# A change to a kernel

A Trainium2 kernel in raw Bass for eight cores. Each change is traced through the code before it is run; then its result is given, and at the end why.

## The inputs

From the reference program:

~~~python
kernel_name = 'mk_prb_d1_jaxref_2048_b23f8f'
def setup_inputs(seed: int = 0):
    np.random.seed(seed)
    _w = jnp.asarray
    def _L0_attn_setup():
        import jax, jax.numpy as jnp
        import numpy as np
        B, T, HID = (2, 2048, 2048)
        H, KV, D = (32, 8, 64)
        G = H // KV
        WINDOW = 256
        THETA = 10000.0
        def _rotate_half(u):
            u1, u2 = (u[..., :D // 2], u[..., D // 2:])
            return jnp.concatenate([-u2, u1], axis=-1)
        key = jax.random.key(seed)
        ks = jax.random.split(key, 10)
        s_in = 1.0 / np.sqrt(HID)
        s_o = 1.0 / np.sqrt(H * D)
        return {'x': jax.random.normal(ks[0], (B, T, HID), jnp.float32), 'Wq': jax.random.normal(ks[1], (HID, H * D), jnp.float32) * s_in, 'bq': jax.random.normal(ks[2], (H * D,), jnp.float32) * 0.01, 'Wk': jax.random.normal(ks[3], (HID, KV * D), jnp.float32) * s_in, 'bk': jax.random.normal(ks[4], (KV * D,), jnp.float32) * 0.01, 'Wv': jax.random.normal(ks[5], (HID, KV * D), jnp.float32) * s_in, 'bv': jax.random.normal(ks[6], (KV * D,), jnp.float32) * 0.01, 'Wo': jax.random.normal(ks[7], (H * D, HID), jnp.float32) * s_o, 'bo': jax.random.normal(ks[8], (HID,), jnp.float32) * 0.01, 'sinks': jax.random.normal(ks[9], (H,), jnp.float32) * 0.1}
    _L0_attn_in = _L0_attn_setup()
    def _L0_ffn_setup():
        import jax, jax.numpy as jnp
        import numpy as np
        EPS = 1e-05
        def _quant_weight(w):
            scale = jnp.mean(jnp.abs(w)) + EPS
            wq = jnp.clip(jnp.round(w / scale), -1.0, 1.0)
            return (wq, scale)
        def _quant_act(x):
            s = jnp.max(jnp.abs(x), axis=-1, keepdims=True) / 127.0 + EPS
            xq = jnp.clip(jnp.round(x / s), -128.0, 127.0)
            return (xq, s)
        def _qlinear(x, w):
            wq, ws = _quant_weight(w)
            xq, xs = _quant_act(x)
            y = jnp.einsum('bsi,oi->bso', xq, wq)
            return y * xs * ws
        key = jax.random.key(seed)
        k1, k2, k3, k4 = jax.random.split(key, 4)
        H, I = (2048, 8192)
        x = jax.random.normal(k1, (4, 4096, H), dtype=jnp.float32)
        w_gate = jax.random.normal(k2, (I, H), dtype=jnp.float32) * (1.0 / np.sqrt(H))
        w_up = jax.random.normal(k3, (I, H), dtype=jnp.float32) * (1.0 / np.sqrt(H))
        w_down = jax.random.normal(k4, (H, I), dtype=jnp.float32) * (1.0 / np.sqrt(I))
        return {'x': x, 'w_gate': w_gate, 'w_up': w_up, 'w_down': w_down}
    _L0_ffn_in = _L0_ffn_setup()
    _d = {
        "L0_attn_x": _L0_attn_in["x"],
        "L0_attn_Wq": _L0_attn_in["Wq"],
        "L0_attn_bq": _L0_attn_in["bq"],
        "L0_attn_Wk": _L0_attn_in["Wk"],
        "L0_attn_bk": _L0_attn_in["bk"],
        "L0_attn_Wv": _L0_attn_in["Wv"],
        "L0_attn_bv": _L0_attn_in["bv"],
        "L0_attn_Wo": _L0_attn_in["Wo"],
        "L0_attn_bo": _L0_attn_in["bo"],
        "L0_attn_sinks": _L0_attn_in["sinks"],
        "L0_ffn_w_gate": _L0_ffn_in["w_gate"],
        "L0_ffn_w_up": _L0_ffn_in["w_up"],
        "L0_ffn_w_down": _L0_ffn_in["w_down"],
    }
    _x0 = _d["L0_attn_x"]
    _d["L0_attn_x"] = jax.random.normal(jax.random.fold_in(jax.random.key(seed), 1), (8, 2048, 2048), dtype=_x0.dtype)
    del _x0
    return _d
~~~

## The kernel

This version passes the check below. Parts that the changes do not touch are left out, as marked.

~~~python
import numpy as np
import ml_dtypes
import concourse.bass as bass
import concourse.mybir as mybir
from concourse.bass_utils import run_bass_kernel_spmd
from contextlib import ExitStack
F32 = mybir.dt.float32
BF16 = mybir.dt.bfloat16
F8 = mybir.dt.float8e4
AX = mybir.AxisListType.X
AF = mybir.ActivationFunctionType
OP = mybir.AluOpType
C23 = 12582912.0
NEG = -1.0e30
E = 2048; HD = 2048; KVD = 512; D = 64; H = 32; NKV = 8; GQ = 4; II = 8192
# ... lines 16 to 41 left out
def build_nc(T):
    c = Ctx()
    c.T = T
    c.TCN = T // 128
# ... lines 46 to 52 left out
    c.x_d = din("x", [T, E])
# ... lines 54 to 66 left out
    c.xnh_d = scrd("xnh_sp", [2, 128, 8192], BF16)
    c.xnl_d = scrd("xnl_sp", [2, 128, 8192], BF16)
# ... lines 69 to 74 left out
    def gsb(name, shape, dt):
        return c.ges.enter_context(nc.sbuf_tensor(name, shape, dt))
    c.sem = lambda name: c.ges.enter_context(nc.semaphore(name))
    class DQ:
        def __init__(self, name, nslots):
            self.sems = [c.sem(f"{name}{i}") for i in range(nslots)]
            self.tot = [0] * nslots
        def inc(self, inst, slot=0):
            inst.then_inc(self.sems[slot], 16)
            self.tot[slot] += 16
            return (slot, self.tot[slot])
        def wait(self, eng, mark):
            eng.wait_ge(self.sems[mark[0]], mark[1])
# ... lines 88 to 90 left out
    c.idb_t = gsb("idb_t", [128, 128], BF16)
# ... lines 92 to 98 left out
    c.phz = c.sem("phz")
# ... lines 100 to 106 left out
def _attn(c):
    nc, blk, T, TCN = c.nc, c.blk, c.T, c.TCN
    cur = [(nc.sbuf_base + 31) // 32 * 32]
    def at(name, shape, dt, nbytes, off=None):
        if off is None:
            off = cur[0]
            cur[0] += (nbytes + 31) // 32 * 32
        return nc.alloc_sbuf_tensor_at(name, shape, dt, offset=off)
    xnh = at("xnh", [128, 2 * 8192], BF16, 32768)
    xnl = at("xnl", [128, 2 * 8192], BF16, 32768)
# ... lines 117 to 129 left out
    wL = [at(f"wL{i}", [128, 2048], BF16, 4096) for i in range(2)]
    qs = [at(f"qs{i}", [128, 512], F32, 2048) for i in range(2)]
    rb = [at(f"rb{i}", [128, 512], F32, 2048) for i in range(2)]
    rt2 = at("rt2", [128, 512], F32, 2048)
# ... lines 134 to 141 stand in the diff
    xn = [at(f"xn{i}", [128, E], F32, 8192) for i in range(2)]
    xhb = [at(f"xhb{i}", [128, E], BF16, 4096) for i in range(2)]
    xlb = [at(f"xlb{i}", [128, E], BF16, 4096) for i in range(2)]
    xqb = at("xqb", [128, E], BF16, 4096)
    stx = [at(f"stx{i}", [128, E], BF16, 4096) for i in range(2)]
    sth = at("sth", [128, E], BF16, 4096, o_kv[1])
    stl = at("stl", [128, E], BF16, 4096, o_kv[1] + 4096)
# ... lines 149 to 160 left out
    pln = [es1.enter_context(nc.psum_tensor(f"pln{i}", [128, 1024], BF16))
# ... lines 162 to 166 left out
    pP = psm("pP", [128, 1024])
    pf = [psm("pfq0", [128, 512]), psm("pfq1", [128, 512])]
    qC = c.DQ("qC", 1); qX = c.DQ("qX", 3); qW = c.DQ("qW", 2)
    qXs = c.DQ("qXs", 2); qNs = c.DQ("qNs", 2); qXr = c.DQ("qXr", 2)
# ... lines 171 to 178 stand in the diff
    s_hi = c.sem("s_hi"); v_fin = c.sem("v_fin"); p_car = c.sem("p_car")
    t_s = c.sem("t_s"); v_mx = c.sem("v_mx"); s_ex = c.sem("s_ex")
    v_rc = c.sem("v_rc"); p_nm = c.sem("p_nm"); t_t = c.sem("t_t")
    s_ph = c.sem("s_ph"); v_pl = c.sem("v_pl"); t_av = c.sem("t_av")
    s_oh = c.sem("s_oh"); v_ol = c.sem("v_ol")
    v_z1 = c.sem("v_z1"); s_z1 = c.sem("s_z1")
    mk = {}
# ... lines 186 to 211 left out
    NPRE = len(jobs)
# ... lines 213 to 256 left out
    for j, (h, kind, i, ch) in enumerate(jobs):
# ... lines 258 to 260 left out
    widx = {w: n for n, w in enumerate(wblk)}
# ... lines 262 to 268 left out
    def unit(U):
        h, r = U // 128, U % 128
        b, tl = r // 8, r % 8
        t = 8 * h + tl
# ... lines 273 to 287 stand in the diff
                if i >= 2:
                    eng.wait_ge(v_wl, i - 1)
                mk["w", i] = qW.inc(eng.dma_start(
                    out=wst[i % 2][:],
                    in_=c.wqkv_d[w_src(n), :, hf * 1024:(hf + 1) * 1024]), i % 2)
        def load_trig(h, ch):
            qT.inc(eng.dma_start(out=cosT[:, ch * 512:(ch + 1) * 512],
                                 in_=c.cos_d[:, (2 * h + ch) * 512:
                                             (2 * h + ch + 1) * 512]), ch)
# ... lines 297 to 329 stand in the diff
        def load_z(n):
            if n >= 2:
                m = n - 2
# ... lines 333 to 336 left out
            src = (c.wg_d, c.wu_d)[n // 64][(n % 64) // 2, :,
                                            (n % 2) * 2048:(n % 2 + 1) * 2048]
            mk["z", n] = qZ.inc(eng.dma_start(out=wsb[n % 2][:], in_=src), n % 2)
        load_w(6)
        for G in range(0, NG):
            for n in wsplit.get(G - 1, []):
                if n + 1 < NW:
                    load_w(n + 1)
            for j in jend.get(G - 1, []):
                h, kind, i, ch = jobs[j]
# ... lines 347 to 351 left out
            for j in jend.get(G - 3, []):
                h, kind, i, ch = jobs[j]
# ... lines 354 to 357 left out
            if U is not None and U % 4 == 3:
                h, b, tl, t, nk = unit(U)
# ... lines 360 to 368 left out
            if U is not None and U >= 128:
# ... lines 370 to 372 left out
                elif U - 128 + 1 < 128:
                    load_z(U - 128 + 1)
    @blk.vector
    def _(eng):
        nown = [0]
        def done(ins):
            nown[0] += 1
            ins.then_inc(v_own, 1)
        def own():
            eng.wait_ge(v_own, nown[0])
        eng.memset(c.eps_t[:], 1e-5)
        qC.wait(eng, mk["consts"])
# ... lines 385 to 405 stand in the diff
                              op1=OP.mult).then_inc(v_xn, 1)
            eng.wait_ge(v_xn, t + 1)
            done(eng.tensor_reduce(out=mv[:, 4:5], in_=xn[t % 2][:], axis=AX, op=OP.max,
                                   apply_absolute_value=True))
            own()
            done(eng.tensor_scalar(out=c.xs_all[:, t:t + 1], in0=mv[:, 4:5],
                                   scalar1=1.0 / 127.0, scalar2=1e-5, op0=OP.mult,
# ... lines 413 to 435 stand in the diff
                sc = 0.125 if wblk[n][1] == "Q" else 1.0
                sl = slice(hf * 1024, (hf + 1) * 1024)
                eng.wait_ge(s_wh, i + 1)
                eng.scalar_tensor_tensor(out=wL[n % 2][:, sl], in0=wst[i % 2][:],
                                         scalar=sc, in1=wH[n % 2][:, sl], op0=OP.mult,
                                         op1=OP.subtract, reverse1=False).then_inc(v_wl, 1)
        def rot(j):
            h, kind, i, ch = jobs[j]
            if kind == "V":
                eng.wait_ge(t_job, j + 1)
                if j >= 2:
                    eng.wait_ge(s_hi, j - 1)
                    eng.wait_ge(v_fin, j - 1)
                bsl = bvB[:, i * 128:(i + 1) * 128].unsqueeze(1).broadcast_to([128, 4, 128])
                eng.tensor_tensor(out=rb[j % 2][:].rearrange("p (t x) -> p t x", t=4),
                                  in0=pf[j % 2][:].rearrange("p (t x) -> p t x", t=4),
                                  in1=bsl, op=OP.add).then_inc(v_r, 1)
                eng.wait_ge(v_r, j + 1)
                eng.memset(smt[0][:, 7:8], 0.0).then_inc(v_jf, 1)
                return
            k = qk_idx[j]
            eng.wait_ge(t_rt, k + 1)
            qT.wait(eng, mk["trig", h, ch])
            if j >= 1:
                eng.wait_ge(v_r, j)
            eng.tensor_tensor(out=rt2[:], in0=pf[j % 2][:],
                              in1=sinT[:, ch * 512:(ch + 1) * 512],
                              op=OP.mult).then_inc(v_jf, 1)
            eng.wait_ge(v_jf, j + 1)
            eng.wait_ge(p_cos, k + 1)
            eng.tensor_tensor(out=rb[j % 2][:], in0=rb[j % 2][:], in1=rt2[:],
                              op=OP.add).then_inc(v_r, 1)
        def job_out(j):
            h, kind, i, ch = jobs[j]
            if kind == "Q":
                hi, lo = qH[i % 2], qL[i % 2]
            elif kind == "K":
                hi, lo = kH[i % 2], kL[i % 2]
            else:
                hi, lo = vH[i % 2], vL[i % 2]
            sl = slice(ch * 512, (ch + 1) * 512)
            eng.wait_ge(s_hi, j + 1)
# ... lines 478 to 502 stand in the diff
            eng.wait_ge(s_ph, U + 1)
            eng.tensor_tensor(
                out=ptL[U % 2][:].rearrange("p (h x) -> p h x", h=2)[:, :, c0:384],
# ... lines 506 to 508 left out
        def row_max(U):
            h, b, tl, t, nk = unit(U)
# ... lines 511 to 513 left out
            if tl < 2:
# ... lines 515 to 534 left out
        for G in range(-1, NG):
            pu, ns = prev_u(G), next_s(G)
# ... lines 537 to 545 left out
            for j in jend.get(G - 2, []):
                job_out(j)
            for n in wsplit.get(G, []):
                w_lo(n)
            if ns is not None and G in G_PRE:
                row_max(ns)
                recips(ns)
            U = unit_of(G)
            if U is not None and U >= 128 and U % 2 == 1:
                n = U - 128
                qZ.wait(eng, mk["z", n])
                eng.tensor_reduce(out=c.wsum[:, n:n + 1], in_=wsb[n % 2][:], axis=AX,
                                  op=OP.add, apply_absolute_value=True).then_inc(v_z1, 1)
        for k in range(2):
            qO.wait(eng, mk["o", NU // 4 - 2 + k])
        eng.memset(c.dum[:, 1:2], 0.0).then_inc(c.phz, 1)
    @blk.scalar
    def _(eng):
# ... lines 564 to 603 stand in the diff
            for hf in range(2):
                i = 2 * n + hf
                sc = 0.125 if wblk[n][1] == "Q" else 1.0
                qW.wait(eng, mk["w", i])
                eng.activation(out=wH[n % 2][:, hf * 1024:(hf + 1) * 1024],
                               in_=wst[i % 2][:], func=AF.Copy, bias=0.0,
                               scale=sc).then_inc(s_wh, 1)
        def q_in(j):
            h, kind, i, ch = jobs[j]
            if kind == "V":
                return
            k = qk_idx[j]
            bias = c.bq_t[:, i:i + 1] if kind == "Q" else c.bk_t[:, i:i + 1]
            eng.wait_ge(t_job, j + 1)
            if j >= 2 and j - 2 in qk_idx:
                eng.wait_ge(t_rt, qk_idx[j - 2] + 1)
                eng.wait_ge(p_cos, qk_idx[j - 2] + 1)
            eng.activation(out=qs[j % 2][:], in_=pf[j % 2][:], func=AF.Identity,
                           bias=bias, scale=1.0).then_inc(s_qs, 1)
        def job_hi(j):
            h, kind, i, ch = jobs[j]
            sl = slice(ch * 512, (ch + 1) * 512)
            eng.wait_ge(v_r, j + 1)
            if kind == "Q":
                hi = qH[i % 2]
                n = 128 * h + 8 * (i - 1)
                if n > 0:
                    eng.wait_ge(t_s, n)
            else:
                hi = (kH if kind == "K" else vH)[i % 2]
                if h == 0 and i == 1:
                    for r in range(2):
                        qNs.wait(eng, mk["ns", TCN - 1, r])
                n = 128 * h + 32 * (i - 1)
                if n > 0:
                    eng.wait_ge(t_s if kind == "K" else t_av, n)
                if h == 1 or i >= 2:
                    eng.wait_ge(p_car, min(i - 1, 4) if h == 0 else 4)
# ... lines 642 to 669 stand in the diff
            eng.wait_ge(t_t, U + 1)
            if U >= 2:
                eng.wait_ge(t_av, U - 1)
            eng.activation(
                out=ptH[U % 2][:].rearrange("p (h x) -> p h x", h=2)[:, :, c0:384],
                in_=pP[:].rearrange("p (h x) -> p h x", h=2)[:, :, c0:384],
                func=AF.Copy, bias=0.0, scale=1.0).then_inc(s_ph, 1)
        def exps(U):
            h, b, tl, t, nk = unit(U)
# ... lines 679 to 682 left out
            for hd in range(2):
                eng.activation(out=pb[U % 2][:, hd * 392 + c0:hd * 392 + 385],
                               in_=pS[U % 2][:, hd * 512 + c0:hd * 512 + 385],
                               func=AF.Exp, bias=smt[U % 2][:, hd:hd + 1], scale=1.0,
                               accum_out=smt[U % 2][:, 2 + hd:3 + hd]).then_inc(s_ex, 1)
        def o_hi(U):
            k = (U // 4) % 2
            eng.wait_ge(t_av, U + 1)
            if U >= 8 and U % 4 == 0:
                qO.wait(eng, mk["o", U // 4 - 2])
            eng.activation(out=oH[k][:, (U % 4) * 128:(U % 4 + 1) * 128],
                           in_=pP[:, 0:128],
                           func=AF.Copy, bias=0.0, scale=1.0).then_inc(s_oh, 1)
        for G in range(-1, NG):
            pu, ns = prev_u(G), next_s(G)
# ... lines 698 to 705 left out
            for j in jend.get(G - 1, []):
                job_hi(j)
            for n in wsplit.get(G, []):
                w_hi(n)
            if ns is not None and G in G_PRE:
                exps(ns)
            U = unit_of(G)
            if U is not None and U >= 128 and U % 2 == 0:
                n = U - 128
                qZ.wait(eng, mk["z", n])
                eng.activation(out=wsb[n % 2][:], in_=wsb[n % 2][:], func=AF.Abs,
                               bias=0.0, scale=1.0,
                               accum_out=c.wsum[:, n:n + 1]).then_inc(s_z1, 1)
        eng.activation(out=c.dum[:, 0:1], in_=c.eps_t[:], func=AF.Copy, bias=0.0,
                       scale=0.0).then_inc(c.phz, 1)
    @blk.gpsimd
    def _(eng):
# ... lines 723 to 729 stand in the diff
            if j not in qk_idx:
                return
            h, kind, i, ch = jobs[j]
            eng.wait_ge(s_qs, qk_idx[j] + 1)
            if j >= 2:
                eng.wait_ge(s_hi, j - 1)
                eng.wait_ge(v_fin, j - 1)
            qT.wait(eng, mk["trig", h, ch])
            eng.tensor_tensor(out=rb[j % 2][:], in0=qs[j % 2][:],
                              in1=cosT[:, ch * 512:(ch + 1) * 512],
                              op=OP.mult).then_inc(p_cos, 1)
        def carry(j):
            h, kind, i, ch = jobs[j]
            if h != 0 or ch != 1 or kind == "Q":
# ... lines 744 to 749 left out
            for dst, src in pr:
                ins = eng.tensor_copy(out=dst[:, i * 256:(i + 1) * 256],
                                      in_=src[i % 2][:, 768:1024])
            if kind == "V":
                ins.then_inc(p_car, 1)
# ... lines 755 to 766 stand in the diff
            for hd in range(2):
                sl = slice(hd * 392 + c0, hd * 392 + 384)
                eng.wait_ge(v_rc, 2 * U + hd + 1)
                eng.tensor_scalar(out=pb[U % 2][:, sl], in0=pb[U % 2][:, sl],
                                  scalar1=smt[U % 2][:, 4 + hd:5 + hd], scalar2=None,
                                  op0=OP.mult).then_inc(p_nm, 1)
        for G in range(-1, NG):
            ns = next_s(G)
            if ns is not None and G not in G_PRE:
                norm(ns)
            for j in jend.get(G, []):
                cos_part(j)
            if ns is not None and G in G_PRE:
                norm(ns)
            if G == 0:
                for j in range(NPRE):
                    carry(j)
            for j in jend.get(G - 3, []):
                carry(j)
        eng.memset(c.dum[:, 2:3], 0.0).then_inc(c.phz, 1)
# ... lines 787 to 812 stand in the diff
                j = pend.pop(0)[0]
                eng.wait_ge(s_qs, qk_idx[j] + 1)
                eng.matmul(pf[j % 2][:], c.RT_t[:], qs[j % 2][:], start=True,
                           stop=True).then_inc(t_rt, 1)
        def job_begin(j):
            h, kind, i, ch = jobs[j]
            n = widx[h, kind, i]
            if ch == 0:
                eng.wait_ge(s_wh, 2 * n + 2)
                eng.wait_ge(v_wl, 2 * n + 2)
# ... lines 823 to 830 stand in the diff
            h, kind, i, ch = jobs[j]
            wi = widx[h, kind, i] % 2
            if kind == "V":
                tl, r = k // 48, k % 48
                kt, ps = r // 3, r % 3
                w = (wL if ps == 1 else wH)[wi][:, kt * 128:(kt + 1) * 128]
                o = ch * 8192 + kt * 512 + tl * 128
                x = (xnl if ps == 2 else xnh)[:, o:o + 128]
                return eng.matmul(pf[j % 2][:, tl * 128:(tl + 1) * 128], x, w,
# ... lines 840 to 842 left out
            o = ch * 8192 + kt * 512
            x = (xnl if ps == 1 else xnh)[:, o:o + 512]
            return eng.matmul(pf[j % 2][:], w, x, start=(k == 0), stop=(k == 47))
        state = [0, 0]
        def fill(ticks, stop_at):
            while ticks > 0 and state[0] < stop_at:
# ... lines 849 to 854 left out
                for k in range(state[1], state[1] + n):
                    ins = job_mm(j, k)
                ticks -= n * per
                state[1] += n
                if state[1] == tot:
                    ins.then_inc(t_job, 1)
# ... lines 861 to 865 left out
            rope()
            for p in pend:
                p[1] -= 1
# ... lines 869 to 887 stand in the diff
            c0 = (3 - nk) * 128
            need = jpos[h, "Q", b, tl // 4]
# ... lines 890 to 897 stand in the diff
                eng.wait_ge(s_ex, 2 * (U - 2) + 2)
            for ps in range(3):
                for hd in range(2):
                    rows = slice(hd * 64, hd * 64 + 64)
                    q = (qL if ps == 2 else qH)[b % 2][rows, tl * 128:(tl + 1) * 128]
# ... lines 903 to 905 left out
                    st = ps == 0
                    if h == 1 and tl < 2:
                        w = 256 - tl * 128
                        eng.matmul(pS[U % 2][:, o:o + w], q,
                                   kc[rows, g * 256 + tl * 128:(g + 1) * 256],
                                   start=st, stop=False)
# ... lines 912 to 917 left out
            for hd in range(2):
# ... lines 919 to 922 left out
                ins = eng.matmul(pS[U % 2][:, o + 256:o + 384], c.idb_t[:],
                                 mask2[:, 128:256], start=False, stop=True)
            ins.then_inc(t_s, 1)
        def transp(U):
            h, b, tl, t, nk = unit(U)
            for hd in (1, 0):
# ... lines 929 to 931 left out
                for kc in range(3 - nk, 3):
                    ins = eng.transpose(
# ... lines 934 to 936 left out
            ins.then_inc(t_t, 1)
        def avs(U):
            h, b, tl, t, nk = unit(U)
            g = b // 4
            eng.wait_ge(v_fin, jpos[h, "V", g, tl // 4] + 1)
            eng.wait_ge(v_pl, U + 1)
            for kc in range(3 - nk, 3):
                for ps in range(3):
                    for hd in range(2):
# ... lines 946 to 953 left out
                        ins = eng.matmul(
# ... lines 955 to 958 left out
            ins.then_inc(t_av, 1)
        scores(0)
        for G in range(0, NG):
            pu, ns, U = prev_u(G), next_s(G), unit_of(G)
# ... lines 963 to 988 left out
def _wo(c):
    nc, blk, T, TCN = c.nc, c.blk, c.T, c.TCN
# ... lines 991 to 1005 left out
    s_wo = c.sem("s_wo"); v_wo = c.sem("v_wo"); t_y = c.sem("t_y")
    t_bo = c.sem("t_bo"); v_bo = c.sem("v_bo"); v_y0 = c.sem("v_y0"); v_ty = c.sem("v_ty")
    s_d = c.sem("s_d"); v_d = c.sem("v_d")
    mk = {}
    @blk.sync
    def _(eng):
# ... lines 1012 to 1042 left out
        eng.wait_ge(v_ty, TCN)
# ... lines 1044 to 1060 left out
    def _(eng):
        eng.wait_ge(c.phz, PB)
        q_b.wait(eng, mk["bo"])
        for eb in range(4):
            ins = eng.matmul(p15[1][:, eb * 512:(eb + 1) * 512], c.on1_t[:],
                             xb15[0:1, eb * 512:(eb + 1) * 512], start=True, stop=True)
        ins.then_inc(t_bo, 1)
        for t in range(TCN):
            pp = p15[t % 2]
            q_o.wait(eng, mk["o", t])
# ... lines 1071 to 1074 left out
            for hdc in range(16):
# ... lines 1076 to 1079 left out
                for eb in range(4):
# ... lines 1081 to 1085 left out
                    ins = eng.matmul(a, ll, wh, start=False, stop=(hdc == 15))
            ins.then_inc(t_y, 1)
        eng.wait_ge(v_y0, TCN)
        eng.transpose(p15[0][:, 0:128], c.idf_t[:], c.idf_t[:]).then_inc(c.phz, 1)
    @blk.vector
    def _(eng):
        eng.wait_ge(c.phz, PB)
        eng.wait_ge(t_bo, 1)
        eng.tensor_copy(out=bo_b[:], in_=p15[1][:]).then_inc(v_bo, 1)
# ... lines 1095 to 1099 left out
        for t in range(TCN):
            for n in (4 * t + 1, 4 * t + 3):
                q_d.wait(eng, mk["d", n])
# ... lines 1103 to 1106 left out
            if t >= 2:
                q_y.wait(eng, mk["y", t - 2])
            eng.tensor_tensor(out=ty[t % 2][:], in0=p15[t % 2][:], in1=bo_b[:],
                              op=OP.add).then_inc(v_y0, 1)
            q_x.wait(eng, mk["x", t])
            eng.wait_ge(v_y0, t + 1)
            eng.tensor_tensor(out=ty[t % 2][:], in0=ty[t % 2][:], in1=xb15[:],
                              op=OP.add).then_inc(v_ty, 1)
        q_y.wait(eng, mk["y", TCN - 2])
        q_y.wait(eng, mk["y", TCN - 1])
        eng.memset(c.dum[:, 1:2], 0.0).then_inc(c.phz, 1)
    @blk.scalar
    def _(eng):
        eng.wait_ge(c.phz, PB)
        for i in range(16):
            q_w.wait(eng, mk["w", i])
            eng.activation(out=woh_s[:, i * 2048:(i + 1) * 2048], in_=stg[i % 2][:],
                           func=AF.Copy, bias=0.0, scale=1.0).then_inc(s_wo, 1)
        for n in range(0, 64, 2):
            q_d.wait(eng, mk["d", n])
            eng.activation(out=stg[n % 2][:], in_=stg[n % 2][:], func=AF.Abs, bias=0.0,
                           scale=1.0,
                           accum_out=c.wsum[:, 128 + n:129 + n]).then_inc(s_d, 1)
        eng.activation(out=c.dum[:, 0:1], in_=c.eps_t[:], func=AF.Copy, bias=0.0,
                       scale=0.0).then_inc(c.phz, 1)
    es.close()
def _ffn(c):
    nc, blk, T, TCN, SCN = c.nc, c.blk, c.T, c.TCN, c.SCN
# ... lines 1135 to 1142 left out
    def at(name, shape, dt, nbytes, off=None):
        if off is None:
            off = cur[0]
            cur[0] += (nbytes + 31) // 32 * 32
        return nc.alloc_sbuf_tensor_at(name, shape, dt, offset=off)
# ... lines 1148 to 1182 left out
    v_sc = c.sem("v_sc"); t_sc = c.sem("t_sc")
    v_ts = c.sem("v_ts"); s_sg = c.sem("s_sg"); v_zq = c.sem("v_zq")
    t_u = c.sem("t_u"); v_g = c.sem("v_g"); s_si = c.sem("s_si")
    v_z = c.sem("v_z"); v_m = c.sem("v_m"); s_ab = c.sem("s_ab")
    t_rm = c.sem("t_rm"); v_rm = c.sem("v_rm"); v_bc = c.sem("v_bc")
    t_bc = c.sem("t_bc"); v_xb = c.sem("v_xb")
    t_k = c.sem("t_k"); t_zf = c.sem("t_zf"); v_y = c.sem("v_y")
    v_sm = c.sem("v_sm"); v_zt = c.sem("v_zt")
    mk = {}
# ... lines 1192 to 1196 left out
    def grp(k):
# ... lines 1198 to 1247 left out
    def _(eng):
        eng.wait_ge(c.phz, PB)
        def load(tile):
# ... lines 1251 to 1257 left out
            if tile[0] == "w":
                _, g, j = tile
                src = (c.wg_d, c.wu_d)[j % 2][g, :, (j // 2) * 1024:(j // 2 + 1) * 1024]
            elif tile[0] == "d":
                cb, kt = tile[1] // 32, 2 * (tile[1] % 32)
                src = c.wd_d[cb, :, kt * 512:(kt + 2) * 512]
            else:
                _, t, p = tile
                if t % 4 == 0 and p == 0:
                    for i in range(4):
                        q_zs.wait(eng, mk[("z", UL + t + i)])
                src = c.zt_d[t, :, p * 1024:(p + 1) * 1024]
# ... lines 1270 to 1294 left out
        for k in range(NK):
# ... lines 1296 to 1298 left out
            else:
                q_zs.wait(eng, mk[("z", NU - 4 + k)])
# ... lines 1301 to 1317 left out
        q_yo.wait(eng, mk[("o", NK - 2)])
        q_yo.wait(eng, mk[("o", NK - 1)])
    @blk.vector
    def _(eng):
        eng.wait_ge(c.phz, PB)
        nsm = [0]
        def done(ins):
            nsm[0] += 1
            ins.then_inc(v_sm, 1)
# ... lines 1327 to 1331 left out
        done(eng.tensor_reduce(out=smf[:, 0:3],
                               in_=c.wsum[:].rearrange("p (m x) -> p m x", m=3),
                               axis=AX, op=OP.add))
        self_wait()
        eng.tensor_copy(out=smf[:, 12:13], in_=smf[:, 0:1]).then_inc(v_sc, 1)
        eng.wait_ge(t_sc, 1)
        done(eng.tensor_scalar(out=smf[:, 3:6], in0=pT[:, 0:3],
                               scalar1=float(2.0 ** -24), scalar2=1e-5,
                               op0=OP.mult, op1=OP.add))
        self_wait()
        done(eng.reciprocal(out=smf[:, 6:9], in_=smf[:, 3:6]))
        done(eng.tensor_scalar(out=xsu[:], in0=c.xs_all[:], scalar1=smf[:, 4:5],
                               scalar2=None, op0=OP.mult))
        self_wait()
        done(eng.reciprocal(out=epsz[:], in_=xsu[:]))
        done(eng.tensor_scalar(out=xssw[:], in0=xsu[:], scalar1=smf[:, 5:6],
                               scalar2=None, op0=OP.mult))
        self_wait()
        done(eng.tensor_scalar(out=epsz[:], in0=epsz[:], scalar1=1e-5, scalar2=None,
                               op0=OP.mult))
        self_wait()
        eng.tensor_copy(out=smf[:, 13:14], in_=epsz[:, 0:1]).then_inc(v_sc, 1)
        def quant(tile):
            n = pos[tile]
            col = 8 if tile[0] == "d" else 6 + tile[2] % 2
            q_it.wait(eng, mk[tile])
            eng.tensor_scalar(out=ring[n % 4][:], in0=ring[n % 4][:],
                              scalar1=smf[:, col:col + 1], scalar2=C23,
                              op0=OP.mult, op1=OP.add).then_inc(v_ts, 1)
        def zquant(tile):
            n = pos[tile]
            _, t, p = tile
            q_it.wait(eng, mk[tile])
            sl = mB[:, t * 128:(t + 1) * 128].unsqueeze(1).broadcast_to([128, 8, 128])
            r3 = ring[n % 4][:].rearrange("p (k x) -> p k x", k=8)
            eng.tensor_tensor(out=r3, in0=r3, in1=sl, op=OP.mult).then_inc(v_zt, 1)
# ... lines 1368 to 1374 left out
            eng.tensor_scalar(out=zqT[t % 2][:, p * 1024:(p + 1) * 1024],
                              in0=ring[n % 4][:], scalar1=C23, scalar2=C23,
                              op0=OP.add, op1=OP.subtract).then_inc(v_zq, 1)
        for j in range(8):
            quant(("w", 0, j))
        def bcast(col4, i):
            if i >= 1:
                eng.wait_ge(t_bc, i)
            for j in range(4):
                ins = eng.tensor_scalar(out=bc[:, j * 128:(j + 1) * 128], in0=ones[:],
                                        scalar1=col4[:, j:j + 1], scalar2=None,
                                        op0=OP.mult)
                if j == 3:
                    ins.then_inc(v_bc, 1)
        def bcast_out(dst, i):
            eng.wait_ge(t_bc, i + 1)
            eng.tensor_copy(out=dst, in_=pB[:]).then_inc(v_xb, 1)
# ... lines 1392 to 1395 left out
        def gate(u):
            g, s, b = unit(u)
            eng.wait_ge(t_u, u + 1)
            if u >= 4:
                eng.wait_ge(v_m, u - 3)
                q_zs.wait(eng, mk[("z", u - 4)])
            eng.tensor_tensor(out=za[u % 4][:], in0=pu6[2 * (u % 3)][:],
                              in1=xsB[:, s * 512:(s + 1) * 512],
                              op=OP.mult).then_inc(v_g, 1)
        def zmul(u):
            eng.wait_ge(s_si, u + 1)
            eng.tensor_tensor(out=za[u % 4][:], in0=za[u % 4][:],
                              in1=pu6[2 * (u % 3) + 1][:],
                              op=OP.mult).then_inc(v_z, 1)
# ... lines 1410 to 1417 left out
        def row_scale(s):
# ... lines 1419 to 1424 left out
            ins = eng.scalar_tensor_tensor(out=s2c[:, cs], in0=smf[:, 9:13],
# ... lines 1426 to 1483 left out
    def _(eng):
        eng.wait_ge(c.phz, PB)
        eng.wait_ge(v_sc, 2)
        def sign(tile):
            n = pos[tile]
            eng.wait_ge(v_ts, nsg[tile])
            if tile[0] == "w":
                _, g, j = tile
                o = ((g % 2) * 2 + j % 2) * 4096 + (j // 2) * 1024
                dst = w8[:, o:o + 1024]
                if g >= 2 and j == 0:
                    eng.wait_ge(t_u, min(8 * (g - 1), UL))
            else:
                i = tile[1]
                if i < 64:
                    dst = wdA[:, i * 1024:(i + 1) * 1024]
                else:
                    if i % 16 == 0:
                        eng.wait_ge(t_u, UL + 4 * ((i - 64) // 16 + 1))
                    dst = wdB[:, (i - 64) * 1024:(i - 63) * 1024]
            eng.activation(out=dst, in_=ring[n % 4][:], func=AF.Sign, bias=nC23[:],
                           scale=1.0, saturate=False).then_inc(s_sg, 1)
        def zabs(u):
            eng.wait_ge(v_z, u + 1)
            eng.activation(out=pu6[2 * (u % 3)][:], in_=za[u % 4][:], func=AF.Abs,
                           bias=0.0, scale=1.0).then_inc(s_ab, 1)
        for j in range(8):
            sign(("w", 0, j))
        for u in range(NU):
# ... lines 1513 to 1516 left out
            eng.activation(out=za[u % 4][:], in_=za[u % 4][:], func=AF.Silu, bias=0.0,
                           scale=smf[:, 3:4]).then_inc(s_si, 1)
# ... lines 1519 to 1653 left out
    xs = np.ascontiguousarray(np.asarray(L0_attn_x, np.float32))
# ... lines 1655 to 1660 left out
def kernel(**inputs):
    T = 2048
# ... lines 1663 to 1666 left out
~~~

## The check

Each version is built for the chip and then run in the instruction-level simulator with its race detector on. The run must end, and the outputs must be finite and agree with the reference within bounds. A version can fail by a data race, a semaphore race, a deadlock, NaN or inf, wrong values, a read of memory that it has not written, or a refusal by the build. The simulator fills memory that was never written with NaN and refuses most reads of bytes that still belong to an earlier tile.

## Change 1, to the kernel above

~~~diff
--- before.py
+++ after.py
@@ -134,8 +134,8 @@
     bvB = at("bvB", [128, 512], F32, 2048)
     snk = at("snk", [128, H], F32, 128)
     mask2 = at("mask2", [128, 256], BF16, 512)
-    lst = [at(f"lst{i}", [128, 24], F32, 96) for i in range(2)]
-    lmv = [at(f"lmv{i}", [128, 8], F32, 32) for i in range(2)]
+    lst = [at(f"lst{i}", [128, 24], F32, 96) for i in range(4)]
+    lmv = [at(f"lmv{i}", [128, 8], F32, 32) for i in range(4)]
     smt = [at(f"smt{i}", [128, 8], F32, 32) for i in range(2)]
     o_L = cur[0]
     xb = [at(f"xb{i}", [128, E], F32, 8192) for i in range(3)]
@@ -171,8 +171,9 @@
     qT = c.DQ("qT", 2); qO = c.DQ("qOs", 2); qZ = c.DQ("qZ", 2)
     v_bn = c.sem("v_bn"); s_std = c.sem("s_std"); v_xn = c.sem("v_xn")
     s_xh = c.sem("s_xh"); p_xl = c.sem("p_xl"); v_xq = c.sem("v_xq")
-    s_xq = c.sem("s_xq"); t_ln = c.sem("t_ln"); s_le = c.sem("s_le")
-    v_le = c.sem("v_le"); v_own = c.sem("v_own"); v_cst = c.sem("v_cst")
+    s_xq = c.sem("s_xq"); t_lh = c.sem("t_lh"); t_ll = c.sem("t_ll")
+    t_lq = c.sem("t_lq"); s_lh = c.sem("s_lh"); s_lq = c.sem("s_lq")
+    s_ll = c.sem("s_ll"); v_ll = c.sem("v_ll"); v_own = c.sem("v_own"); v_cst = c.sem("v_cst")
     s_wh = c.sem("s_wh"); v_wl = c.sem("v_wl")
     t_job = c.sem("t_job"); s_qs = c.sem("s_qs"); t_rt = c.sem("t_rt")
     p_cos = c.sem("p_cos"); v_jf = c.sem("v_jf"); v_r = c.sem("v_r")
@@ -273,15 +274,17 @@
         return h, b, tl, t, min(t, 2) + 1
     @blk.sync
     def _(eng):
+        def load_x(t):
+            if t >= 3:
+                eng.wait_ge(v_xn, t - 2)
+            mk["x", t] = qX.inc(eng.dma_start(
+                out=xb[t % 3][:], in_=c.x_d[t * 128:(t + 1) * 128, :]), t % 3)
+        for t in range(2):
+            load_x(t)
         for dst, src in [(c.idb_t, c.idb_d), (c.idf_t, c.idf_d), (c.RT_t, c.RT_d),
                          (c.on1_t, c.on1_d), (c.bq_t, c.bq_d), (c.bk_t, c.bk_d),
                          (snk, c.sinks_d), (bvB, c.bv_d), (mask2, c.mask_d)]:
             mk["consts"] = qC.inc(eng.dma_start(out=dst[:], in_=src), 0)
-        def load_x(t):
-            if t >= 3:
-                eng.wait_ge(s_xq, t - 2)
-            mk["x", t] = qX.inc(eng.dma_start(
-                out=xb[t % 3][:], in_=c.x_d[t * 128:(t + 1) * 128, :]), t % 3)
         def load_w(n):
             for hf in range(2):
                 i = 2 * n + hf
@@ -297,33 +300,39 @@
             mk["trig", h, ch] = qT.inc(eng.dma_start(
                 out=sinT[:, ch * 512:(ch + 1) * 512],
                 in_=c.sin_d[:, (2 * h + ch) * 512:(2 * h + ch + 1) * 512]), ch)
-        def store_ln(t):
-            eng.wait_ge(s_le, 4 * (t + 1))
+        def store_xq(t):
+            eng.wait_ge(s_lq, 2 * (t + 1))
             s, tl = t // 4, t % 4
             mk["xs", t] = qXs.inc(eng.dma_start(
                 out=c.xq_d[s].rearrange("p (e x) -> p e x", e=16)[
                     :, :, tl * 128:(tl + 1) * 128],
                 in_=stx[t % 2][:].rearrange("p (e x) -> p e x", e=16)), t % 2)
-            if t >= 8:
-                eng.wait_ge(v_le, 2 * (t + 1))
-                for i, (d, st) in enumerate([(c.xnh_d, sth), (c.xnl_d, stl)]):
-                    mk["ns", t, i] = qNs.inc(eng.dma_start(
-                        out=d[s - 2].rearrange("p (e x) -> p e x", e=16)[
-                            :, :, tl * 128:(tl + 1) * 128],
-                        in_=st[:].rearrange("p (e x) -> p e x", e=16)), i)
-        for t in range(2):
-            load_x(t)
+        def store_n(t, i):
+            s, tl = t // 4, t % 4
+            if i == 0:
+                eng.wait_ge(s_lh, 2 * (t + 1))
+            else:
+                eng.wait_ge(s_ll, t + 1)
+                eng.wait_ge(v_ll, t + 1)
+            mk["ns", t, i] = qNs.inc(eng.dma_start(
+                out=(c.xnh_d, c.xnl_d)[i][s - 2].rearrange("p (e x) -> p e x", e=16)[
+                    :, :, tl * 128:(tl + 1) * 128],
+                in_=(sth, stl)[i][:].rearrange("p (e x) -> p e x", e=16)), i)
+        load_x(2)
         load_w(0)
-        load_x(2)
         for ch in range(2):
             load_trig(0, ch)
-        for t in range(17):
-            if t in (0, 1, 8, 10, 12):
-                load_w({0: 1, 1: 2, 8: 3, 10: 4, 12: 5}[t])
+        for t in range(TCN + 1):
             if t + 3 < TCN:
                 load_x(t + 3)
+            if 8 <= t < TCN:
+                store_n(t, 0)
             if t >= 1:
-                store_ln(t - 1)
+                store_xq(t - 1)
+            if t >= 9:
+                store_n(t - 1, 1)
+            if t in (2, 5, 10, 12, 14):
+                load_w({2: 1, 5: 2, 10: 3, 12: 4, 14: 5}[t])
         for s in range(2):
             qXs.wait(eng, mk["xs", TCN - 2 + s])
             qNs.wait(eng, mk["ns", TCN - 1, s])
@@ -385,21 +394,20 @@
         eng.tensor_scalar(out=c.bq_t[:], in0=c.bq_t[:], scalar1=0.125, scalar2=None,
                           op0=OP.mult).then_inc(v_cst, 1)
         def bn(t):
-            st = lst[t % 2]
+            st = lst[t % 4]
             qX.wait(eng, mk["x", t])
             for i in range(4):
                 ins = eng.bn_stats(out=st[:, i * 6:(i + 1) * 6],
                                    in_=xb[t % 3][:, i * 512:(i + 1) * 512])
             done(ins)
             own()
-            eng.bn_aggr(out=lmv[t % 2][:, 0:2], in_=st[:]).then_inc(v_bn, 1)
+            eng.bn_aggr(out=lmv[t % 4][:, 0:2], in_=st[:]).then_inc(v_bn, 1)
         def ln(t):
-            mv = lmv[t % 2]
+            mv = lmv[t % 4]
             eng.wait_ge(s_std, t + 1)
             done(eng.reciprocal(out=mv[:, 3:4], in_=mv[:, 2:3]))
             if t >= 2:
-                eng.wait_ge(p_xl, t - 1)
-                eng.wait_ge(s_xh, t - 1)
+                eng.wait_ge(s_xq, t - 1)
             own()
             eng.tensor_scalar(out=xn[t % 2][:], in0=xb[t % 3][:], scalar1=mv[:, 0:1],
                               scalar2=mv[:, 3:4], op0=OP.subtract,
@@ -413,23 +421,25 @@
                                    op1=OP.add))
             own()
             done(eng.reciprocal(out=mv[:, 5:6], in_=c.xs_all[:, t:t + 1]))
+        def ln_q(t):
+            eng.wait_ge(p_xl, t + 1)
+            eng.wait_ge(s_xh, t + 1)
             own()
-            eng.tensor_scalar(out=xb[t % 3][:], in0=xn[t % 2][:], scalar1=mv[:, 5:6],
-                              scalar2=C23, op0=OP.mult, op1=OP.add).then_inc(v_xq, 1)
+            eng.tensor_scalar(out=xn[t % 2][:], in0=xn[t % 2][:],
+                              scalar1=lmv[t % 4][:, 5:6], scalar2=C23, op0=OP.mult,
+                              op1=OP.add).then_inc(v_xq, 1)
         def ln_out(t):
             s, tl = t // 4, t % 4
             if t >= 9:
                 qNs.wait(eng, mk["ns", t - 1, 1])
-            for i in range(2):
-                eng.wait_ge(t_ln, 6 * t + 3 + i)
-                if t < 8:
-                    dst = xnl[:, s * 8192:(s + 1) * 8192].rearrange(
-                        "p (e x) -> p e x", e=16)[:, 8 * i:8 * i + 8,
-                                                  tl * 128:(tl + 1) * 128]
-                else:
-                    dst = stl[:].rearrange("p (e x) -> p e x", e=16)[:, 8 * i:8 * i + 8, :]
-                eng.tensor_copy(out=dst, in_=pln[2 + i][:].rearrange(
-                    "p (e x) -> p e x", e=8)).then_inc(v_le, 1)
+            eng.wait_ge(t_ll, 2 * t + 1)
+            if t < 8:
+                dst = xnl[:, s * 8192:(s + 1) * 8192].rearrange(
+                    "p (e x) -> p e x", e=16)[:, 0:8, tl * 128:(tl + 1) * 128]
+            else:
+                dst = stl[:].rearrange("p (e x) -> p e x", e=16)[:, 0:8, :]
+            eng.tensor_copy(out=dst, in_=pln[2][:].rearrange(
+                "p (e x) -> p e x", e=8)).then_inc(v_ll, 1)
         def w_lo(n):
             for hf in range(2):
                 i = 2 * n + hf
@@ -478,25 +488,26 @@
             eng.tensor_tensor(out=lo[:, sl], in0=rb[j % 2][:], in1=hi[:, sl],
                               op=OP.subtract).then_inc(v_fin, 1)
         bn(0)
+        bn(1)
         for t in range(TCN + 1):
-            if t + 1 < TCN:
-                bn(t + 1)
             if t < TCN:
                 ln(t)
-            if t >= 1:
+            if 1 <= t <= TCN:
                 ln_out(t - 1)
-            if t in (0, 1, 8, 9, 11, 13):
-                w_lo({0: 0, 1: 1, 8: 2, 9: 3, 11: 4, 13: 5}[t])
-            if t == 5:
-                rot(0)
-            if t == 6:
-                job_out(0)
-            if t == 8:
-                rot(1)
-            if t >= 9 and t - 7 < NPRE:
-                rot(t - 7)
-            if t >= 9 and t - 8 < NPRE:
-                job_out(t - 8)
+            if t in (2, 4, 10, 12, 14, 16):
+                w_lo({2: 0, 4: 1, 10: 2, 12: 3, 14: 4, 16: 5}[t])
+            if t in (7, 9):
+                job_out((t - 7) // 2)
+            if t >= 11 and t - 9 < NPRE:
+                job_out(t - 9)
+            if t in (6, 8):
+                rot(t // 2 - 3)
+            if t >= 10 and t - 8 < NPRE:
+                rot(t - 8)
+            if t + 2 < TCN:
+                bn(t + 2)
+            if t < TCN:
+                ln_q(t)
         def p_lo(U):
             h, b, tl, t, nk = unit(U)
             c0 = (3 - nk) * 128
@@ -564,40 +575,56 @@
         eng.wait_ge(v_cst, 1)
         def std(t):
             eng.wait_ge(v_bn, t + 1)
-            eng.activation(out=lmv[t % 2][:, 2:3], in_=lmv[t % 2][:, 1:2], func=AF.Sqrt,
+            eng.activation(out=lmv[t % 4][:, 2:3], in_=lmv[t % 4][:, 1:2], func=AF.Sqrt,
                            bias=c.eps_t[:], scale=1.0).then_inc(s_std, 1)
         def x_hi(t):
             eng.wait_ge(v_xn, t + 1)
             if t >= 2:
-                eng.wait_ge(t_ln, 6 * (t - 2) + 2)
+                eng.wait_ge(t_lh, 2 * (t - 1))
                 eng.wait_ge(p_xl, t - 1)
             eng.activation(out=xhb[t % 2][:], in_=xn[t % 2][:], func=AF.Copy, bias=0.0,
                            scale=1.0).then_inc(s_xh, 1)
         def x_q(t):
             eng.wait_ge(v_xq, t + 1)
             if t >= 1:
-                eng.wait_ge(t_ln, 6 * t)
-            eng.activation(out=xqb[:], in_=xb[t % 3][:], func=AF.Copy, bias=-C23,
+                eng.wait_ge(t_lq, 2 * t)
+            eng.activation(out=xqb[:], in_=xn[t % 2][:], func=AF.Copy, bias=-C23,
                            scale=1.0).then_inc(s_xq, 1)
-        def ln_out(t):
+        def half_of(ap, e0):
+            return ap.rearrange("p (e x) -> p e x", e=16)[:, e0:e0 + 8, :]
+        def ln_hi(t):
             s, tl = t // 4, t % 4
-            for i, grp in enumerate((0, 1, 4, 5)):
-                eng.wait_ge(t_ln, 6 * t + grp + 1)
-                e0 = 8 * (i % 2)
-                if i >= 2:
-                    if i == 2 and t >= 2:
-                        qXs.wait(eng, mk["xs", t - 2])
-                    dst = stx[t % 2][:].rearrange("p (e x) -> p e x", e=16)[:, e0:e0 + 8, :]
-                elif t < 8:
-                    dst = xnh[:, s * 8192:(s + 1) * 8192].rearrange(
-                        "p (e x) -> p e x", e=16)[:, e0:e0 + 8, tl * 128:(tl + 1) * 128]
+            for i in range(2):
+                eng.wait_ge(t_lh, 2 * t + i + 1)
+                if t < 8:
+                    dst = half_of(xnh[:, s * 8192:(s + 1) * 8192], 8 * i)[
+                        :, :, tl * 128:(tl + 1) * 128]
                 else:
                     if i == 0 and t >= 9:
                         qNs.wait(eng, mk["ns", t - 1, 0])
-                    dst = sth[:].rearrange("p (e x) -> p e x", e=16)[:, e0:e0 + 8, :]
-                eng.activation(out=dst, in_=pln[grp][:].rearrange(
-                    "p (e x) -> p e x", e=8), func=AF.Copy, bias=0.0,
-                    scale=1.0).then_inc(s_le, 1)
+                    dst = half_of(sth[:], 8 * i)
+                eng.activation(out=dst, in_=pln[i][:].rearrange("p (e x) -> p e x", e=8),
+                               func=AF.Copy, bias=0.0, scale=1.0).then_inc(s_lh, 1)
+        def ln_lo(t):
+            s, tl = t // 4, t % 4
+            eng.wait_ge(t_ll, 2 * t + 2)
+            if t < 8:
+                dst = half_of(xnl[:, s * 8192:(s + 1) * 8192], 8)[
+                    :, :, tl * 128:(tl + 1) * 128]
+            else:
+                if t >= 9:
+                    qNs.wait(eng, mk["ns", t - 1, 1])
+                dst = half_of(stl[:], 8)
+            eng.activation(out=dst, in_=pln[3][:].rearrange("p (e x) -> p e x", e=8),
+                           func=AF.Copy, bias=0.0, scale=1.0).then_inc(s_ll, 1)
+        def ln_xq(t):
+            for i in range(2):
+                eng.wait_ge(t_lq, 2 * t + i + 1)
+                if i == 0 and t >= 2:
+                    qXs.wait(eng, mk["xs", t - 2])
+                eng.activation(out=half_of(stx[t % 2][:], 8 * i),
+                               in_=pln[4 + i][:].rearrange("p (e x) -> p e x", e=8),
+                               func=AF.Copy, bias=0.0, scale=1.0).then_inc(s_lq, 1)
         def w_hi(n):
             if n >= 2:
                 eng.wait_ge(t_job, wlast[wblk[n - 2]] + 1)
@@ -642,28 +669,29 @@
             eng.activation(out=hi[:, sl], in_=rb[j % 2][:], func=AF.Copy, bias=0.0,
                            scale=1.0).then_inc(s_hi, 1)
         std(0)
+        std(1)
         for t in range(TCN + 1):
-            if t + 1 < TCN:
-                std(t + 1)
             if t < TCN:
                 x_hi(t)
-            if t >= 1:
-                ln_out(t - 1)
+            if 1 <= t <= TCN:
+                x_q(t - 1)
+                ln_lo(t - 1)
+            if t + 2 < TCN:
+                std(t + 2)
             if t < TCN:
-                x_q(t)
-            if t in (0, 1, 8, 9, 11, 13):
-                w_hi({0: 0, 1: 1, 8: 2, 9: 3, 11: 4, 13: 5}[t])
-            if t == 4:
-                q_in(0)
-            if t == 5:
-                q_in(1)
-                job_hi(0)
-            if t == 8:
-                job_hi(1)
-            if t >= 8 and t - 6 < NPRE:
-                q_in(t - 6)
+                ln_hi(t)
+            if 1 <= t <= TCN:
+                ln_xq(t - 1)
+            if t in (1, 3, 9, 11, 13, 15):
+                w_hi({1: 0, 3: 1, 9: 2, 11: 3, 13: 4, 15: 5}[t])
+            if t in (6, 8):
+                job_hi((t - 6) // 2)
+            if t >= 10 and t - 8 < NPRE:
+                job_hi(t - 8)
+            if t in (5, 6):
+                q_in(t - 5)
             if t >= 9 and t - 7 < NPRE:
-                job_hi(t - 7)
+                q_in(t - 7)
         def p_hi(U):
             h, b, tl, t, nk = unit(U)
             c0 = (3 - nk) * 128
@@ -723,7 +751,7 @@
         def x_lo(t):
             eng.wait_ge(s_xh, t + 1)
             if t >= 2:
-                eng.wait_ge(t_ln, 6 * (t - 2) + 4)
+                eng.wait_ge(t_ll, 2 * (t - 1))
             eng.tensor_tensor(out=xlb[t % 2][:], in0=xn[t % 2][:], in1=xhb[t % 2][:],
                               op=OP.subtract).then_inc(p_xl, 1)
         def cos_part(j):
@@ -755,12 +783,10 @@
         for t in range(TCN + 1):
             if t < TCN:
                 x_lo(t)
-            if t == 4:
-                cos_part(0)
-            if t == 5:
-                cos_part(1)
-            if t >= 8 and t - 6 < NPRE:
-                cos_part(t - 6)
+            if t in (5, 6):
+                cos_part(t - 5)
+            if t >= 9 and t - 7 < NPRE:
+                cos_part(t - 7)
         def norm(U):
             h, b, tl, t, nk = unit(U)
             c0 = (3 - nk) * 128
@@ -787,26 +813,30 @@
     @blk.tensor
     def _(eng):
         qC.wait(eng, mk["consts"])
+        def ln_tr(t, i, src, sem):
+            for g in range(2):
+                for k in range(8):
+                    col = g * 1024 + k * 128
+                    ins = eng.transpose(pln[2 * i + g][:, k * 128:(k + 1) * 128],
+                                        src[:, col:col + 128], c.idb_t[:])
+                ins.then_inc(sem, 1)
         def ln_t(t):
-            for grp in range(6):
-                src = (xhb[t % 2], xlb[t % 2], xqb)[grp // 2]
-                if grp == 0:
-                    eng.wait_ge(s_xh, t + 1)
-                elif grp == 2:
-                    eng.wait_ge(p_xl, t + 1)
-                elif grp == 4:
-                    eng.wait_ge(s_xq, t + 1)
+            if t < TCN:
+                eng.wait_ge(s_xh, t + 1)
                 if t >= 1:
-                    if grp in (2, 3):
-                        eng.wait_ge(v_le, 2 * (t - 1) + grp - 1)
-                    else:
-                        eng.wait_ge(s_le, 4 * (t - 1) + (grp + 1 if grp < 2 else grp - 1))
-                for k in range(8):
-                    col = (grp % 2) * 1024 + k * 128
-                    ins = eng.transpose(pln[grp][:, k * 128:(k + 1) * 128],
-                                        src[:, col:col + 128], c.idb_t[:])
-                    if k == 7:
-                        ins.then_inc(t_ln, 1)
+                    eng.wait_ge(s_lh, 2 * t)
+                ln_tr(t, 0, xhb[t % 2], t_lh)
+            if t >= 1:
+                eng.wait_ge(s_xq, t)
+                if t >= 2:
+                    eng.wait_ge(s_lq, 2 * (t - 1))
+                ln_tr(t - 1, 2, xqb, t_lq)
+            if t < TCN:
+                eng.wait_ge(p_xl, t + 1)
+                if t >= 1:
+                    eng.wait_ge(v_ll, t)
+                    eng.wait_ge(s_ll, t)
+                ln_tr(t, 1, xlb[t % 2], t_ll)
         pend = []
         def rope(force=False):
             while pend and (force or pend[0][1] <= 0):
@@ -823,8 +853,9 @@
             if j >= 2:
                 eng.wait_ge(v_jf, j - 1)
             if h == 0 and j < 4:
-                eng.wait_ge(s_le, 16 * (ch + 1) - 2)
-                eng.wait_ge(v_le, 8 * (ch + 1))
+                eng.wait_ge(s_lh, 8 * (ch + 1))
+                eng.wait_ge(s_ll, 4 * (ch + 1))
+                eng.wait_ge(v_ll, 4 * (ch + 1))
             if h == 1 and kind == "K":
                 qXr.wait(eng, mk["xr", ch])
         def job_mm(j, k):
@@ -869,19 +900,21 @@
         def whole(j):
             for _ in range(4):
                 fill(48, j + 1)
-        for t in range(4):
+        for t in range(5):
             ln_t(t)
         whole(0)
-        ln_t(4)
+        ln_t(5)
         whole(1)
-        for t in (5, 6, 7):
+        for t in (6, 7):
             ln_t(t)
+        rope(True)
+        ln_t(8)
         for j in range(2, 8):
             whole(j)
-            ln_t(j + 6)
+            ln_t(j + 7)
+        ln_t(15)
         rope(True)
-        ln_t(14)
-        ln_t(15)
+        ln_t(16)
         def scores(U):
             h, b, tl, t, nk = unit(U)
             g = b // 4
@@ -890,8 +923,10 @@
             need = max(need, jpos[h, "K", g, tl // 4])
             eng.wait_ge(v_fin, need + 1)
             if U == 0:
-                eng.wait_ge(s_le, 4 * TCN)
-                eng.wait_ge(v_le, 2 * TCN)
+                eng.wait_ge(s_lh, 2 * TCN)
+                eng.wait_ge(s_lq, 2 * TCN)
+                eng.wait_ge(s_ll, TCN)
+                eng.wait_ge(v_ll, TCN)
             if h == 1 and tl == 0 and b % 4 == 0:
                 eng.wait_ge(p_car, 4)
             if U >= 2:
~~~

### Trace

1. The hunks in order.
 - `lst`, `lmv`: 2 to 4 slots, +192 and +64 bytes per partition.
 - Semaphores: `t_ln`, `s_le`, `v_le` become `t_lh/t_ll/t_lq`, `s_lh/s_ll/s_lq`, `v_ll`, a net +4.
 - sync: x loads come first, `load_x` waits on `v_xn`, the stores split into `store_xq` and `store_n`, and `load_w` moves.
 - vector: `bn` runs two ahead; `ln` waits on `s_xq`; the new `ln_q` rounds in place in `xn`; `ln_out` takes only `pln[2]`; job slots shift.
 - scalar: `x_q` reads `xn` one trip later; `ln_hi`, `ln_lo` (`pln[3]`) and `ln_xq` replace `ln_out`; job slots shift.
 - gpsimd: `x_lo` waits on `t_ll`; `cos_part` shifts.
 - tensor: `ln_t(t)` transposes hi(t), xq(t-1), lo(t), over 17 trips; the job interleave shifts; `scores(0)` gets four waits.

2. xb. `load_x(t)` overwrites `xb[t%3]` after `v_xn >= t-2`, so after `ln(t-3)`. Is anything still reading it? The rounding used to write `xb` and now uses `xn`. The remaining readers are `bn_stats` (closed by `own()`) and the `ln` subtraction itself. Load 3 waits for 1, load 15 for 13. The counts agree.

3. xn. Writers are `ln(t)` and the in-place `ln_q(t)`. Readers of the unrounded value: the reduce (followed by `own()`), `x_hi` (`s_xh, t + 1`) and `x_lo` (`p_xl, t + 1`). Both counts are waited for in `ln_q`, whose `own()` also covers the reciprocal in column 5. `x_q(t)` reads after `v_xq, t + 1`, and `ln(t+2)` waits `s_xq >= t+1`. The Trainium skill warns about partially overlapping operands of a single-source vector op. Here input and output are the same pattern, so each element is overwritten only at its own place.

4. lst/lmv. At vector trip t, `bn(t+2)` writes slot (t+2)%4, last used by tile t-2. Its `bn_aggr` read is ordered by `v_bn` to `std`, then `s_std` to `ln(t-2)`. Column 5 of tile t is rewritten in `ln(t+4)`. `ln_q(t)` read it, and `ln(t+2)` already waited `s_xq >= t+1`, which follows `v_xq`. Two slots would not have held tiles t, t+1 and t+2; four do.

5. bf16 sources. `xhb`: `x_hi(t)` waits `t_lh >= 2(t-1)`, so both groups of t-2, plus `p_xl >= t-1` for the GpSimd reader. `xlb`: `t_ll >= 2(t-1)`. `xqb`, single buffer: `x_q(t)` waits `t_lq >= 2t`, so all of tile t-1. At t=1 that is 2, met by xq(0) inside `ln_t(1)`.

6. PSUM. Each `pln` is 1024 bf16 = 2048 bytes, one bank. hi(t) waits `s_lh >= 2t`; xq(t-1) waits `s_lq >= 2(t-1)`; lo(t) waits `v_ll >= t` and `s_ll >= t`, for `pln[2]` on the vector engine and `pln[3]` on the scalar engine. Each wait covers both groups of the previous tile, so no engine reads a bank being rewritten. Attention reuse is gated at U = 0 by 32, 32, 16, 16. The increments total 2·16, 2·16, 16 and 16, which matches.

7. Staging. `stl` halves are written by two engines, each after `ns(t-1,1)`. `store_n(t,1)` waits both `s_ll` and `v_ll` at t+1. `sth` waits `ns(t-1,0)`. `stx` waits `xs(t-2)`. All `mk` keys exist: `store_n(.,1)` runs for 8..15 and `store_xq` for 0..15, and sync is traced first.

8. First trips for a cycle. Vector: `bn(0)`, `bn(1)`, `ln(0)`, `bn(2)`, `ln_q(0)`. Scalar: `std(0)`, `std(1)`, `x_hi(0)`, `std(2)` (needs `bn(2)`, whose load has no wait), `ln_hi(0)`. Tensor: hi(0), then lo(0) after `p_xl` 1. Trip 1: `x_q(0)` needs `v_xq` 1 from `ln_q(0)`; xq(0) in `ln_t(1)` feeds `ln_xq(0)`; `store_xq(0)` needs `s_lq` 2. `bn(3)` needs load 3, issued in sync trip 0. No cycle appears.

9. Weights. `load_w(1)` in sync trip 2 needs `v_wl` 2 from `w_lo(0)` in vector trip 2, whose `w_hi(0)` ran in scalar trip 1. Trips for `load_w(3,4,5)` are 10, 12, 14; `w_lo(2,3,4)` in the same trips release them, and `w_hi(3,4,5)` consume at 11, 13, 15. In sync trip t the load of x(t+3) precedes the weight load, so `bn(t+2)` is not held by it.

10. Jobs 0 and 1. Job 0 needs tiles 0 to 3: `s_lh` 8, `s_ll` 4, `v_ll` 4. The lo(3) evacuations run in trip 4 and do not need `ln_t(5)`. `q_in(0)` sits at the end of scalar trip 5, after `ln_hi(5)` and `ln_xq(4)`, which need `ln_t(5)`. Tensor issues `ln_t(5)` before `whole(1)`, where the rope for job 0 falls due. Could that rope come already in `whole(0)`? The initial delay is in left-out lines. `p[1] -= 1` after each `rope()` suggests a positive one, but that is not visible. The upper bound holds: the old order also needed this rope inside `whole(1)`. `rot(0)` in vector trip 6 then has `t_rt` 1, and `job_hi(0)` follows in scalar trip 6.

11. Job 1: `q_in(1)` in scalar trip 6 needs `ln_t(6)`, issued before `rope(True)`. `rot(1)` in vector trip 8 needs that rope, which precedes `ln_t(8)`. `std(10)` waits for `bn(10)` behind `rot(1)`, and nothing in `rope(True)` needs trip 8.

12. Middle: job 2 runs after `ln_t(8)` and needs `s_ll` and `v_ll` 8, produced in trip 8. `w_hi(2)` in scalar trip 9 follows `ln_hi(9)`, and `whole(2)` precedes `ln_t(9)`. `q_in(2)` follows, so the rope in `whole(3)` can run. `rot(2)` is in vector trip 10, `job_hi(2)` scalar 10, `job_out(2)` vector 11. Job 4 needs `v_jf` 3 from `rot(2)`. `cos_part(4)` in GpSimd trip 11 needs `v_fin` 3 from `job_out(2)`, placed before `rot(3)`.

13. Last: `rot(7)` in vector trip 15 needs the rope after `ln_t(15)`. That transpose needs `ln(15)` and `ln_out(14)`, both ahead of `rot(7)`, and `x_q(14)`, fed by trip 14. Then `ln_q(15)`, `x_q(15)`, `ln_t(16)` and `ln_xq(15)` complete; `job_out(7)` is in trip 16. `ln_t(16)` runs only the xq branch. It closes.

14. Space grows 256 bytes per partition and semaphores by 4; the totals cannot be formed from the printed lines.

15. Weighing: no race, cycle or stale read was found in the printed code. The riskiest new access is the in-place rounding of `xn`, closed by `eng.wait_ge(p_xl, t + 1)`, `eng.wait_ge(s_xh, t + 1)` and `own()`. The residual risk is the hidden rope delay in the new interleave. The forecast is a pass.

Verdict before the run: it passes the check (chance of passing: 83 in 100).

### Result

The version passed the check. It also gave the right result on a Trainium2 chip.

## Why change 1 passed

A near version deadlocked:

~~~text
DeadlockException: Deadlock detected!
simulate(): machine quiescent with 5 timeline(s) still parked — deadlock:
  Core 0: DVE waits for an instruction of its own.
  Core 0: DVE is stuck at I-1314 (EventSemaphore, just before kernel.py:460): v_fin (Sem144) is 2 and must be >= 3. DVE I-1319 (TensorTensor, kernel.py:488) would add 1, but comes 5 instructions after this wait, on the same engine; 93 more instructions would add to it.
  Core 0: PE is stuck at I-11658 (EventSemaphore, just before kernel.py:876): v_jf (Sem141) is 4 and must be >= 5. DVE I-1317 (Memset, kernel.py:464) would add 1, but comes 3 instructions after I-1314, where DVE is stuck; 91 more instructions would add to it.
[cut]
~~~

From that version to this one:

~~~diff
--- before.py
+++ after.py
@@ -490,5 +490,5 @@
         bn(0)
         bn(1)
-        for t in range(TCN + 3):
+        for t in range(TCN + 1):
             if t < TCN:
                 ln(t)
@@ -497,12 +497,12 @@
             if t in (2, 4, 10, 12, 14, 16):
                 w_lo({2: 0, 4: 1, 10: 2, 12: 3, 14: 4, 16: 5}[t])
+            if t in (7, 9):
+                job_out((t - 7) // 2)
+            if t >= 11 and t - 9 < NPRE:
+                job_out(t - 9)
             if t in (6, 8):
                 rot(t // 2 - 3)
             if t >= 10 and t - 8 < NPRE:
                 rot(t - 8)
-            if t in (8, 10):
-                job_out(t // 2 - 4)
-            if t >= 12 and t - 10 < NPRE:
-                job_out(t - 10)
             if t + 2 < TCN:
                 bn(t + 2)
@@ -671,5 +671,5 @@
         std(0)
         std(1)
-        for t in range(TCN + 2):
+        for t in range(TCN + 1):
             if t < TCN:
                 x_hi(t)
@@ -685,8 +685,8 @@
             if t in (1, 3, 9, 11, 13, 15):
                 w_hi({1: 0, 3: 1, 9: 2, 11: 3, 13: 4, 15: 5}[t])
-            if t in (7, 9):
-                job_hi((t - 7) // 2)
-            if t >= 11 and t - 9 < NPRE:
-                job_hi(t - 9)
+            if t in (6, 8):
+                job_hi((t - 6) // 2)
+            if t >= 10 and t - 8 < NPRE:
+                job_hi(t - 8)
             if t in (5, 6):
                 q_in(t - 5)
~~~

The change could most easily have broken on the order of job steps within the vector queue. For a V job, `rot(j)` waits `eng.wait_ge(v_fin, j - 1)`, and only `job_out` raises `v_fin`, on the same in-order engine. So `job_out(j - 2)` must be issued before `rot(j)`. Here `job_out(t - 9)` stands above `rot(t - 8)`: trip 11 runs `job_out(2)`, then `rot(3)`, and trip 12 runs `job_out(3)` before `rot(4)`, which needs three increments and has four issued ahead of it.

The near version placed `rot(4)` ahead of `job_out(2)`, both in trip 12. Its message shows this: DVE I-1314 needs `v_fin` 3 and holds 2, and the TensorTensor that would add 1 comes five instructions later on DVE. The Memset behind the wait is the V branch's `v_jf` increment, which PE lacks at 5.

The scalar shift is needed too. Had `job_hi(2)` stayed in trip 11, it would follow `std(13)`, which waits for `bn(13)`, itself behind `job_out(2)`, which waits for `job_hi(2)` (not run). With `job_hi(t - 8)` it stands in trip 10. The rule comes from the code; the message confirms it.

The trace in hindsight. The forecast was right. Step 12 came nearest: it put `job_out(2)` before `rot(3)`. But it says "cos_part(4) in GpSimd trip 11 needs `v_fin` 3", and that is false: the Memset in the message is in `rot`'s V branch, so job 4 is a V job and `cos_part(4)` returns at `if j not in qk_idx`. The waiter is `rot(4)`, in vector trip 12. The trace never tested `rot`'s own `v_fin` wait, nor `std(13)` ahead of a later `job_hi(2)`. Steps 10 to 13 rested on the left-out job list and rope delay; the pass settles that neither blocks this interleave. The recounted totals hold. Step 4's claim that two slots would not have held the tiles is not borne out by the printed order: `bn(t+2)` stands after `ln(t)`, it and `std(t+2)` write only columns 0 to 2 of `lmv`, and `ln_q(t)` then reads only column 5, which is not rewritten before the `s_xq` wait in `ln(t+2)`. Four slots are safe, but the printed code does not show that they are needed.

To carry over. When job steps are moved between trips of an in-order engine's loop, list each wait whose increment comes from that same engine and check that it is issued earlier. Then follow the cross-engine waits that stand ahead of the moved step in its new trip.
